# Moving the LoRA down-projection and the router into the first phase, with two extra PSUM banks for the products, and the state zeroing, first "other" load and phase boundary rearranged

A Trainium2 kernel in raw Bass for eight cores, reviewed for correctness before it was run.

## The reference

~~~python
import numpy as np
import jax
import jax.numpy as jnp
def _softmax(x, axis=-1):
    return jax.nn.softmax(x, axis=axis)
def _gelu(x):
    return jax.nn.gelu(x, approximate=True)
def _silu(x):
    return jax.nn.silu(x)
def _sigmoid(x):
    return jax.nn.sigmoid(x)
def _layernorm(x, axis=-1, eps=1e-5):
    m = jnp.mean(x, axis=axis, keepdims=True)
    v = jnp.var(x, axis=axis, keepdims=True)
    return (x - m) / jnp.sqrt(v + eps)
def _scatter_add(tgt, idx, src, axis=0):
    return tgt.at[idx].add(src)
def _segment_sum(src, seg, n):
    return jax.ops.segment_sum(src, seg, n)
kernel_name = 'mk_recurrent_d1_jaxref_4096_e75b58'
def setup_inputs(seed: int = 0):
    np.random.seed(seed)
    _w = jnp.asarray
    def _L0_attn_setup():
        import jax, jax.numpy as jnp
        import numpy as np
        HID = 4096
        H = 128
        P = 64
        N = 128
        G = 8
        K = 4
        CH = 128
        INTER = H * P
        CONV_DIM = INTER + 2 * G * N
        PROJ = INTER + CONV_DIM + H
        EPS = 1e-05
        def segsum(x):
            T = x.shape[-1]
            xe = jnp.repeat(x[..., None], T, axis=-1)
            strict = jnp.tril(jnp.ones((T, T), bool), -1)
            s = jnp.cumsum(jnp.where(strict, xe, 0.0), axis=-2)
            keep = jnp.tril(jnp.ones((T, T), bool), 0)
            return jnp.where(keep, s, -jnp.inf)
        def _mamba2(hidden_states, in_proj_w, conv_w, conv_b, dt_bias, A_log, D, norm_weight, out_proj_w):
            b, L, _ = hidden_states.shape
            nchunk = L // CH
            proj = hidden_states @ in_proj_w.T
            gate, hBC, dt = jnp.split(proj, [INTER, INTER + CONV_DIM], axis=-1)
            xp = jnp.pad(hBC.transpose(0, 2, 1), ((0, 0), (0, 0), (K - 1, 0)))
            xc = jax.lax.conv_general_dilated(xp, conv_w, (1,), 'VALID', feature_group_count=CONV_DIM, dimension_numbers=('NCW', 'OIW', 'NCW'))
            hBC = jax.nn.silu((xc + conv_b[None, :, None]).transpose(0, 2, 1))
            hs, Bx, Cx = jnp.split(hBC, [INTER, INTER + G * N], axis=-1)
            A = -jnp.exp(A_log)
            dt = jax.nn.softplus(dt + dt_bias)
            hs = hs.reshape(b, L, H, P)
            rep = H // G
            Bm = jnp.tile(Bx.reshape(b, L, G, N), (1, 1, rep, 1))
            Cm = jnp.tile(Cx.reshape(b, L, G, N), (1, 1, rep, 1))
            D_res = D[None, None, :, None] * hs
            X = (hs * dt[..., None]).reshape(b, nchunk, CH, H, P)
            A_dt = (A[None, None, :] * dt).reshape(b, nchunk, CH, H).transpose(0, 3, 1, 2)
            Bc = Bm.reshape(b, nchunk, CH, H, N)
            Cc = Cm.reshape(b, nchunk, CH, H, N)
            A_cs = jnp.cumsum(A_dt, axis=-1)
            Lmat = jnp.exp(segsum(A_dt))
            Gm = jnp.einsum('bclhn,bcshn->bclsh', Cc, Bc)
            M = Gm * Lmat.transpose(0, 2, 3, 4, 1)
            Y_diag = jnp.einsum('bclsh,bcshp->bclhp', M, X)
            decay_states = jnp.exp(A_cs[..., -1:] - A_cs)
            B_decay = Bc * decay_states.transpose(0, 2, 3, 1)[..., None]
            states = jnp.einsum('bclhn,bclhp->bchpn', B_decay, X)
            states = jnp.concatenate([jnp.zeros_like(states[:, :1]), states], axis=1)
            A_last = jnp.pad(A_cs[..., -1], ((0, 0), (0, 0), (1, 0)))
            decay_chunk = jnp.exp(segsum(A_last)).transpose(0, 3, 2, 1)
            new_states = jnp.einsum('bzjh,bzhpn->bjhpn', decay_chunk, states)
            prev_states = new_states[:, :-1]
            sdo = jnp.exp(A_cs).transpose(0, 2, 3, 1)
            Y_off = jnp.einsum('bclhn,bchpn->bclhp', Cc, prev_states) * sdo[..., None]
            y = (Y_diag + Y_off).reshape(b, L, H, P) + D_res
            scan_out = y.reshape(b, L, INTER)
            xg = scan_out * jax.nn.silu(gate)
            xr = xg.reshape(b, L, G, INTER // G)
            xr = xr * jax.lax.rsqrt(jnp.mean(xr * xr, axis=-1, keepdims=True) + EPS)
            normed = xr.reshape(b, L, INTER) * norm_weight
            return normed @ out_proj_w.T
        key = jax.random.key(seed)
        ks = jax.random.split(key, 6)
        b, L = (2, 2048)
        hidden_states = jax.random.normal(ks[0], (b, L, HID), jnp.float32)
        in_proj_w = jax.random.normal(ks[1], (PROJ, HID), jnp.float32) * HID ** (-0.5)
        conv_w = jax.random.normal(ks[2], (CONV_DIM, 1, K), jnp.float32) * 0.2
        conv_b = jax.random.normal(ks[3], (CONV_DIM,), jnp.float32) * 0.02
        dt_bias = jnp.ones((H,), jnp.float32)
        A_log = jnp.log(jnp.arange(1, H + 1, dtype=jnp.float32))
        D = jnp.ones((H,), jnp.float32)
        norm_weight = jnp.ones((INTER,), jnp.float32)
        out_proj_w = jax.random.normal(ks[4], (HID, INTER), jnp.float32) * INTER ** (-0.5)
        return dict(hidden_states=hidden_states, in_proj_w=in_proj_w, conv_w=conv_w, conv_b=conv_b, dt_bias=dt_bias, A_log=A_log, D=D, norm_weight=norm_weight, out_proj_w=out_proj_w)
    _L0_attn_in = _L0_attn_setup()
    def _L0_ffn_setup():
        import jax, jax.numpy as jnp
        import numpy as np
        IMAGE_START_POS = 34
        Q_START = IMAGE_START_POS + 576 + 1
        Q_END = -1
        LORA_ALPHA = 32
        LORA_RANK = 16
        SCALING = LORA_ALPHA / LORA_RANK
        key = jax.random.key(seed)
        ks = jax.random.split(key, 7)
        B_, S, D, O, E, R = (4, 2048, 4096, 4096, 8, LORA_RANK)
        s = 0.02
        return {'x': jax.random.normal(ks[0], (B_, S, D), jnp.float32), 'W': jax.random.normal(ks[1], (O, D), jnp.float32) * s, 'b': jax.random.normal(ks[2], (O,), jnp.float32) * s, 'A': jax.random.normal(ks[3], (E, R, D), jnp.float32) * s, 'B': jax.random.normal(ks[4], (E, O, R), jnp.float32) * s, 'router_W': jax.random.normal(ks[5], (E, D), jnp.float32) * s, 'router_b': jax.random.normal(ks[6], (E,), jnp.float32) * s}
    _L0_ffn_in = _L0_ffn_setup()
    _d = {
        "L0_attn_hidden_states": _L0_attn_in["hidden_states"],
        "L0_attn_in_proj_w": _L0_attn_in["in_proj_w"],
        "L0_attn_conv_w": _L0_attn_in["conv_w"],
        "L0_attn_conv_b": _L0_attn_in["conv_b"],
        "L0_attn_dt_bias": _L0_attn_in["dt_bias"],
        "L0_attn_A_log": _L0_attn_in["A_log"],
        "L0_attn_D": _L0_attn_in["D"],
        "L0_attn_norm_weight": _L0_attn_in["norm_weight"],
        "L0_attn_out_proj_w": _L0_attn_in["out_proj_w"],
        "L0_ffn_W": _L0_ffn_in["W"],
        "L0_ffn_b": _L0_ffn_in["b"],
        "L0_ffn_A": _L0_ffn_in["A"],
        "L0_ffn_B": _L0_ffn_in["B"],
        "L0_ffn_router_W": _L0_ffn_in["router_W"],
        "L0_ffn_router_b": _L0_ffn_in["router_b"],
    }
    _x0 = _d["L0_attn_hidden_states"]
    _d["L0_attn_hidden_states"] = jax.random.normal(jax.random.fold_in(jax.random.key(seed), 1), (4, 2048, 4096), dtype=_x0.dtype)
    del _x0
    return _d
def reference(L0_attn_hidden_states, L0_attn_in_proj_w, L0_attn_conv_w, L0_attn_conv_b, L0_attn_dt_bias, L0_attn_A_log, L0_attn_D, L0_attn_norm_weight, L0_attn_out_proj_w, L0_ffn_W, L0_ffn_b, L0_ffn_A, L0_ffn_B, L0_ffn_router_W, L0_ffn_router_b):
    def _L0_attn_ref(hidden_states, in_proj_w, conv_w, conv_b, dt_bias, A_log, D, norm_weight, out_proj_w):
        import jax, jax.numpy as jnp
        import numpy as np
        HID = 4096
        H = 128
        P = 64
        N = 128
        G = 8
        K = 4
        CH = 128
        INTER = H * P
        CONV_DIM = INTER + 2 * G * N
        PROJ = INTER + CONV_DIM + H
        EPS = 1e-05
        def segsum(x):
            T = x.shape[-1]
            xe = jnp.repeat(x[..., None], T, axis=-1)
            strict = jnp.tril(jnp.ones((T, T), bool), -1)
            s = jnp.cumsum(jnp.where(strict, xe, 0.0), axis=-2)
            keep = jnp.tril(jnp.ones((T, T), bool), 0)
            return jnp.where(keep, s, -jnp.inf)
        def _mamba2(hidden_states, in_proj_w, conv_w, conv_b, dt_bias, A_log, D, norm_weight, out_proj_w):
            b, L, _ = hidden_states.shape
            nchunk = L // CH
            proj = hidden_states @ in_proj_w.T
            gate, hBC, dt = jnp.split(proj, [INTER, INTER + CONV_DIM], axis=-1)
            xp = jnp.pad(hBC.transpose(0, 2, 1), ((0, 0), (0, 0), (K - 1, 0)))
            xc = jax.lax.conv_general_dilated(xp, conv_w, (1,), 'VALID', feature_group_count=CONV_DIM, dimension_numbers=('NCW', 'OIW', 'NCW'))
            hBC = jax.nn.silu((xc + conv_b[None, :, None]).transpose(0, 2, 1))
            hs, Bx, Cx = jnp.split(hBC, [INTER, INTER + G * N], axis=-1)
            A = -jnp.exp(A_log)
            dt = jax.nn.softplus(dt + dt_bias)
            hs = hs.reshape(b, L, H, P)
            rep = H // G
            Bm = jnp.tile(Bx.reshape(b, L, G, N), (1, 1, rep, 1))
            Cm = jnp.tile(Cx.reshape(b, L, G, N), (1, 1, rep, 1))
            D_res = D[None, None, :, None] * hs
            X = (hs * dt[..., None]).reshape(b, nchunk, CH, H, P)
            A_dt = (A[None, None, :] * dt).reshape(b, nchunk, CH, H).transpose(0, 3, 1, 2)
            Bc = Bm.reshape(b, nchunk, CH, H, N)
            Cc = Cm.reshape(b, nchunk, CH, H, N)
            A_cs = jnp.cumsum(A_dt, axis=-1)
            Lmat = jnp.exp(segsum(A_dt))
            Gm = jnp.einsum('bclhn,bcshn->bclsh', Cc, Bc)
            M = Gm * Lmat.transpose(0, 2, 3, 4, 1)
            Y_diag = jnp.einsum('bclsh,bcshp->bclhp', M, X)
            decay_states = jnp.exp(A_cs[..., -1:] - A_cs)
            B_decay = Bc * decay_states.transpose(0, 2, 3, 1)[..., None]
            states = jnp.einsum('bclhn,bclhp->bchpn', B_decay, X)
            states = jnp.concatenate([jnp.zeros_like(states[:, :1]), states], axis=1)
            A_last = jnp.pad(A_cs[..., -1], ((0, 0), (0, 0), (1, 0)))
            decay_chunk = jnp.exp(segsum(A_last)).transpose(0, 3, 2, 1)
            new_states = jnp.einsum('bzjh,bzhpn->bjhpn', decay_chunk, states)
            prev_states = new_states[:, :-1]
            sdo = jnp.exp(A_cs).transpose(0, 2, 3, 1)
            Y_off = jnp.einsum('bclhn,bchpn->bclhp', Cc, prev_states) * sdo[..., None]
            y = (Y_diag + Y_off).reshape(b, L, H, P) + D_res
            scan_out = y.reshape(b, L, INTER)
            xg = scan_out * jax.nn.silu(gate)
            xr = xg.reshape(b, L, G, INTER // G)
            xr = xr * jax.lax.rsqrt(jnp.mean(xr * xr, axis=-1, keepdims=True) + EPS)
            normed = xr.reshape(b, L, INTER) * norm_weight
            return normed @ out_proj_w.T
        return _mamba2(hidden_states, in_proj_w, conv_w, conv_b, dt_bias, A_log, D, norm_weight, out_proj_w)
    def _L0_ffn_ref(x, W, b, A, B, router_W, router_b):
        import jax, jax.numpy as jnp
        import numpy as np
        IMAGE_START_POS = 34
        Q_START = IMAGE_START_POS + 576 + 1
        Q_END = -1
        LORA_ALPHA = 32
        LORA_RANK = 16
        SCALING = LORA_ALPHA / LORA_RANK
        x_q = x[:, Q_START:Q_END, :]
        q = x_q.mean(axis=1)
        logits = q @ router_W.T + router_b
        routing = jax.nn.softmax(logits, axis=-1)
        base = x @ W.T + b
        t = jnp.einsum('bsd,erd->bser', x, A)
        lora = jnp.einsum('bser,eor,be->bso', t, B, routing) * SCALING
        return base + lora
    x = L0_attn_hidden_states
    xn = _layernorm(x, axis=-1)
    s = _L0_attn_ref(xn, L0_attn_in_proj_w, L0_attn_conv_w, L0_attn_conv_b, L0_attn_dt_bias, L0_attn_A_log, L0_attn_D, L0_attn_norm_weight, L0_attn_out_proj_w)
    g = _silu(_L0_ffn_ref(xn, L0_ffn_W, L0_ffn_b, L0_ffn_A, L0_ffn_B, L0_ffn_router_W, L0_ffn_router_b))
    x = x + s * g
    return x
~~~

## The kernel before

This version passed the check below.

Parts that the change does not touch are left out, as marked.

~~~python
import contextlib
import numpy as np
import ml_dtypes
import concourse.bass as bass
import concourse.mybir as mybir
from concourse.bass_utils import run_bass_kernel_spmd
F32 = mybir.dt.float32
BF16 = mybir.dt.bfloat16
AF = mybir.ActivationFunctionType
ALU = mybir.AluOpType
AX = mybir.AxisListType
HID = 4096
H = 128
G = 8
CH = 128
INTER = 8192
T = 1024
W = 1152
NCH = 8
NB = 64
EPS = 1e-5
SCALING = 2.0
QWIN = 1436.0
def look_back(b):
    return (0, 48, 64, 80, 80, 80, 80, 80)[b] if b < 8 else 104
class Queue:
    def __init__(self, st, nc, name):
        self.name = name
        self.sem = st.enter_context(nc.semaphore("s_" + name))
        self.n = 0
        self.todo = []
        self.passed = {}
    def wait(self, *toks):
        for tok in toks:
            if tok is None:
# ... lines 36 to 39 left out
            self.passed[id(sem)] = v
            self.todo.append(lambda e, s=sem, v=v: e.wait_ge(s, v))
    def op(self, fn, *toks):
        self.wait(*toks)
        self.n += 1
        self.todo.append(lambda e, f=fn, s=self.sem: f(e).then_inc(s, 1))
        return (self.sem, self.n)
    def mute(self, fn, *toks):
        self.wait(*toks)
        self.todo.append(lambda e, f=fn: f(e))
    def now(self):
        return (self.sem, self.n)
class Port:
    def __init__(self, st, nc, name):
        self.sem = st.enter_context(nc.semaphore("d_" + name))
        self.n = 0
    def go(self, q, out, in_, *toks):
        q.wait(*toks)
        self.n += 16
        q.todo.append(lambda e, o=out, i=in_, s=self.sem: e.dma_start(out=o, in_=i).then_inc(s, 16))
        return (self.sem, self.n)
    def now(self):
        return (self.sem, self.n)
def build_nc():
    nc = bass.Bass("TRN2", target_bir_lowering=False)
    def ext(name, shape, dt=F32):
        return nc.dram_tensor(name, shape, dt, kind="ExternalInput").ap()
    def scratch(name, shape, dt):
        return nc.dram_tensor(name, shape, dt, kind="Internal").ap()
# ... lines 69 to 92 left out
    outT = nc.dram_tensor("outT", [HID, T], F32, kind="ExternalOutput").ap()
    scr_G = scratch("scr_G", [G, 128, T], BF16)
    scr_B = scratch("scr_B", [G, 128, T], BF16)
    scr_C = scratch("scr_C", [G, 128, T], BF16)
    scr_acs = scratch("scr_acs", [128, T], F32)
    scr_el = scratch("scr_el", [128, 8], F32)
    scr_y = scratch("scr_y", [NB, 128, T], BF16)
    scr_n = scratch("scr_n", [NB, 128, T], BF16)
    scr_gg = scratch("scr_gg", [32, 128, T], BF16)
    scr_rt = scratch("scr_rt", [1, 8], F32)
    scr_n0 = scratch("scr_n0", [128, INTER], F32)
    scr_elf = scratch("scr_elf", [128, 2], F32)
    scr_eh = scratch("scr_eh", [1, 128], F32)
    st = contextlib.ExitStack()
    with st:
        SY = Queue(st, nc, "sync")
        GP = Queue(st, nc, "gpsimd")
        PE = Queue(st, nc, "tensor")
        V = Queue(st, nc, "vector")
        A = Queue(st, nc, "scalar")
        PORTS = []
        def port(name):
            p = Port(st, nc, name)
            PORTS.append(p)
            return p
        bank = [st.enter_context(nc.psum_tensor(f"bank{i}", [128, 512], F32)) for i in range(8)]
# ... lines 119 to 122 left out
        def const(name, cols, dt):
            size = cols * (2 if dt == BF16 else 4)
            off = top[0]
            top[0] = off + (size + 31) // 32 * 32
# ... lines 127 to 156 left out
        XZ = base + 6400
        assert top[0] <= XZ
        WZ = XZ + 32 * W * 2
        Z = WZ + 4 * 8192
# ... lines 161 to 179 left out
        dd = [at("dd0", T, F32, Z + 67104), at("dd1", T, F32, Z + 63008)]
        stb = at("stb", 1024, BF16, Z + 71200)
        y1 = at("y1", 512, F32, Z + 73248)
        yg = [at(f"yg{i}", 512, BF16, Z + 75296 + 1024 * i) for i in range(2)]
# ... lines 184 to 187 left out
        bfl = at("bfl", HID, BF16, Z + 91680)
        rwt_sb = at("rwt_sb", 256, F32, Z + 28672)
        hmask_sb = at("hmask_sb", 128, F32, Z + 29696)
        xt = [at(f"xt{i}", HID, F32, o) for i, o in enumerate((Z + 58912, Z + 75296, Z))]
        hbc1 = at("hbc1", 1155, F32, Z + 30720)
        xh = [at("xh0", HID, BF16, Z + 91680), at("xh1", HID, BF16, Z + 16384)]
        dtr = at("dtr", W, F32, Z + 54304)
        acs = at("acs", W, F32, Z + 79904)
        dtmp = at("dtmp", W, F32, Z + 84512)
        dec = at("dec", 1024, F32, Z + 24576)
        gst = [at(f"gst{i}", 512, BF16, Z + 16384 + 1024 * i) for i in range(4)]
        t2 = at("t2", T, BF16, Z + 20480)
        NR1 = 27
        zer = at("zer", 128, F32, Z + 30208)
        btst = at("btst", T, BF16, Z + 50720)
        gstg = [at("gstg0", 512, BF16, Z + 52768), at("gstg1", 512, BF16, Z + 35360)]
        FZ = Z + 16384
        sF = at("sF", INTER, F32, FZ)
        xnF = at("xnF", 32 * 259, BF16, FZ + 32768)
        xnF3 = xnF[:, :].rearrange("p (k t) -> p k t", k=32)
        F0 = FZ + 32768 + 16576
# ... lines 209 to 230 left out
        wo = [at("wo0", 8192, BF16, Z), at("wo1", 8192, BF16, WZ + 16384), at("wo2", 8192, BF16, WZ)]
        pxt = [port(f"xt{i}") for i in range(3)]
        x_ld = {ti: pxt[ti].go(SY, xt[ti][:, :], x_win[ti * 128:(ti + 1) * 128, :]) for ti in range(2)}
        pc = port("consts")
        pc.go(SY, ident_sb[:, :], ident)
        i_ld = pc.go(SY, qm_sb[:, :], qmask)
        x_ld[2] = pxt[2].go(SY, xt[2][:, :], x_win[256:384, :])
        pk = port("consts2")
        for dst, src in [(dtb_sb, dt_bias), (identf_sb, identf), (convw_sb, convw), (convb_sb, convb),
                         (alog_sb, a_log), (hmask_sb, hmask), (cmask_sb, cmask), (rwt_sb, rwt),
                         (d_sb, d_col), (nw_sb, nw_col), (fb_sb, ffn_bias)]:
            pk.go(GP, dst[:, :], src, x_ld[1])
        pk.go(GP, half_sb[0:1, :], half_in)
        c_ld = pk.go(GP, rb_sb[0:1, :], router_b)
        V.op(lambda e: e.memset(beps[:, :], EPS))
        V.op(lambda e: e.memset(bone[:, :], 1.0))
        V.op(lambda e: e.memset(ones_sb[:, :], 1.0))
        c_v = V.op(lambda e: e.memset(zer[:, :], 0.0))
        slabs = [w_in_s[144]]
        for g in range(8):
            slabs += [w_in_s[128 + g], w_in_s[136 + g]]
        for b in range(NB):
            slabs += [w_in_s[64 + b], w_in_s[b]]
        slabs.append(a_s)
        slabs += [w_ffn_s[o] for o in range(32)]
        pw = [port(f"w{i}") for i in range(4)]
        w_ld = []
        w_free = {}
        group_free = [None, None]
        groups = [0]
        def load_slab():
            i = len(w_ld)
            if i >= len(slabs):
                return
            w_ld.append(pw[i % 4].go(GP, wr[i % 4][:, :], slabs[i], w_free.get(i - 4)))
        for _ in range(3):
            load_slab()
        done = [0]
        def product(i, c0, n, toks=(), extra=None):
            p = groups[0] % 2
            groups[0] += 1
            pb = bank[p]
            wsb = wr[i % 4]
            PE.wait(w_ld[i], group_free[p], *toks)
            for k in range(32):
                last = k == 31 and extra is None
                f = lambda e, k=k, last=last: e.matmul(
                    pb[:, 0:n], wsb[:, k * 128:(k + 1) * 128], xn[:, k * W + c0:k * W + c0 + n],
                    start=(k == 0), stop=last, skip_group_check=True)
                if last:
                    tok = PE.op(f)
                else:
                    PE.mute(f)
                if k % 8 == 7 and k != 31:
                    yield
            if extra is not None:
                tok = extra(pb)
            return p, pb, tok
        def slab(cols, take, extra=None):
            i = done[0]
            done[0] += 1
            for ci, (c0, n) in enumerate(cols):
                p, pb, tok = yield from product(
                    i, c0, n, extra=None if extra is None else lambda pb, ci=ci: extra(pb, ci))
                if ci == len(cols) - 1:
# ... lines 296 to 299 left out
        THIRDS = [(0, 384), (384, 384), (768, 384)]
# ... lines 301 to 303 left out
        CTHIRDS = [(125, 259), (384, 384), (768, 384)]
        HALVES = [(128, 512), (640, 512)]
        xt_free = [None, None, None]
        xh_free = [None, None]
        def stats(n, xb, ld):
            i = n % 2
            V.wait(ld, c_v)
            for j in range(8):
                s = V.op(lambda e, j=j: e.bn_stats(bst[i][:, j * 6:(j + 1) * 6],
# ... lines 313 to 327 left out
        def q_sum(i, s, col):
            PE.wait(s, i_ld)
            for k in range(32):
                f = lambda e, k=k, first=(qn[0] == 0): e.matmul(
# ... lines 332 to 346 left out
        def transpose_tile(ti, s):
            i = ti % 2
            PE.wait(s, i_ld)
            for kb in range(4):
                pbf = bank[2 + kb][:, :].bitcast(BF16)
                PE.wait(tr_free[kb])
                for j in range(8):
                    k = kb * 8 + j
# ... lines 355 to 359 left out
        dt_ev = []
        def take_dt(ci, pb, tok):
            t = A.op(lambda e: e.activation(dtr[:, ci * 384:(ci + 1) * 384], pb[:, 0:384], AF.Identity,
                                            bias=dtb_sb[:, 0:1]), tok, c_ld)
# ... lines 364 to 368 left out
        def take_hbc(cols, key, u, c00=None):
            c00 = cols[0][0] if c00 is None else c00
            def take(ci, pb, tok):
                c0, n = cols[ci]
                t = A.op(lambda e: e.activation(hb[u][:, 3 + c0 - c00:3 + c0 - c00 + n], pb[:, 0:n], AF.Copy),
# ... lines 374 to 378 left out
        later = []
        def first_piece(si, ci):
            cols, take = first[si]
            gen = product(si, *cols[ci], toks=tuple(tr_free))
# ... lines 383 to 397 left out
        for ti in range(9):
            xb = ti % 3
            if ti > 2:
                x_ld[ti] = pxt[xb].go(SY, xt[xb][:, :], x_win[ti * 128:(ti + 1) * 128, :], xt_free[xb])
            s = stats(ti, xb, x_ld[ti])
            if ti > 0:
                tr = list(tr_free)
                for kb in (0, 2):
                    dst = xn3[:, kb * 8:(kb + 1) * 8, (ti - 1) * 128:ti * 128]
# ... lines 407 to 409 left out
            if ti > 0:
                for kb in (1, 3):
                    dst = xn3[:, kb * 8:(kb + 1) * 8, (ti - 1) * 128:ti * 128]
                    src = bank[2 + kb][:, :].bitcast(BF16).rearrange("p (k t) -> p k t", k=8)
                    tr_free[kb] = A.op(lambda e, dst=dst, src=src: e.activation(dst, src, AF.Copy), tr_tok[kb])
            first_take()
            transpose_tile(ti, s)
            if ti >= 3:
                first_piece(ti % 3, ti // 3 - 1)
            if ti == 3:
                load_slab()
        evict_tile(8)
        first_take()
        for si in (1, 2, 0):
            first_piece(si, 2)
            first_take()
        for _ in range(3):
            load_slab()
        done[0] = 3
        conv_free = [None]
        def conv(cf, n, dst, ev, free, u=0, sh=0):
            w = convw_sb[:, cf * 4:cf * 4 + 4]
            src = hb[u]
            s = V.op(lambda e: e.tensor_scalar(cacc[:, 0:n], src[:, sh:sh + n], w[:, 0:1], None, ALU.mult),
                     ev, conv_free[0], pad[0], c_ld)
            for k in (1, 2, 3):
                s = V.op(lambda e, k=k: e.scalar_tensor_tensor(cacc[:, 0:n], src[:, sh + k:sh + k + n],
                                                               w[:, k:k + 1], cacc[:, 0:n],
                                                               ALU.mult, ALU.add), s)
            hb_free[u] = s
            s = A.op(lambda e: e.activation(dst, cacc[:, 0:n], AF.Silu, bias=convb_sb[:, cf:cf + 1]),
                     s, *free)
            conv_free[0] = s
# ... lines 443 to 450 left out
        s = A.op(lambda e: e.activation(dtmp[:, :], dtmp[:, :], AF.Exp), s)
        dl = A.op(lambda e: e.activation(dtmp[:, :], dtmp[:, :], AF.Ln, bias=bone[:, 0:1]), s)
        acol_tok = V.op(lambda e: e.tensor_scalar(acol_sb[:, :], acol_sb[:, :], -1.0, None, ALU.mult), acol_tok)
        s = V.op(lambda e: e.scalar_tensor_tensor(dtr[:, :], dtr[:, :], 0.0, dtmp[:, :], ALU.max, ALU.add), dl)
        s = V.op(lambda e: e.tensor_tensor(dtr[:, 0:128], dtr[:, 0:128], hmask_sb[:, :], ALU.mult), s, c_ld)
        dt_tok = s
        s = V.op(lambda e: e.tensor_scalar(dtmp[:, :], dtr[:, :], acol_sb[:, 0:1], None, ALU.mult), s, acol_tok)
        for c in range(9):
            acs_tok = V.op(lambda e, c=c: e.tensor_tensor_scan(
                acs[:, c * 128:(c + 1) * 128], ones_sb[:, :], dtmp[:, c * 128:(c + 1) * 128], 0.0,
                ALU.mult, ALU.add), s)
        pacs, pel, pz = port("acs"), port("el"), port("zero")
        acs_st = pacs.go(SY, scr_acs, acs[:, 128:W], acs_tok)
        for j in range(8):
            s = A.op(lambda e, j=j: e.activation(dec[:, j * 128:(j + 1) * 128], acs[:, j * 128:(j + 1) * 128],
                                                 AF.Exp, scale=-1.0, bias=acs[:, j * 128 + 127:j * 128 + 128]),
                     acs_tok)
        dec_tok = V.op(lambda e: e.tensor_tensor(dec[:, :], dec[:, :], dtr[:, 0:1024], ALU.mult), s)
        el_tok = A.op(lambda e: e.activation(
            el_sb[:, :], acs[:, 128:W].rearrange("h (c l) -> h c l", l=128)[:, :, 127], AF.Exp), acs_tok)
        eh_tok = A.op(lambda e: e.activation(eh_sb[:, :], acs[:, 127:128], AF.Exp), acs_tok)
        el_st = pel.go(SY, scr_el, el_sb[:, :], el_tok)
        eal_ld = pel.go(SY, eal[:, :], scr_el.rearrange("h c -> (h c)").rearrange("(o f) -> o f", o=1)
                        .broadcast_to((128, 1024)), el_st, *own_ln)
        z_st = pz.go(SY, scr_n0.rearrange("n (j c) -> n j c", j=64),
                     zer[:, :].rearrange("n (o c) -> n o c", o=1).broadcast_to((128, 64, 128)), c_v)
        tb_free = [None, None]
        fl = {}
        def tables(src, off, dst, neg, rdy):
            for hf in range(2):
                p = 3 + hf
                PE.wait(rdy, tb_free[hf], tr_free[hf + 1])
                for j in range(4):
                    c = hf * 4 + j
                    f = lambda e, j=j, c=c, p=p: e.transpose(
                        bank[p][:, j * 128:(j + 1) * 128], src[:, off + c * 128:off + (c + 1) * 128],
                        identf_sb[:, :])
                    tok = PE.op(f) if j == 3 else PE.mute(f)
                d_ = dst[:, hf * 512:(hf + 1) * 512]
                if neg:
                    tb_free[hf] = V.op(lambda e, d_=d_, p=p: e.tensor_scalar(d_, bank[p][:, :], -1.0, None,
                                                                             ALU.mult), tok)
                else:
                    tb_free[hf] = V.op(lambda e, d_=d_, p=p: e.tensor_copy(d_, bank[p][:, :]), tok)
            fl["dt_pe"] = tok
        def window_flag():
            tok = PE.op(lambda e: e.matmul(bank[6][0:1, 0:128], acs[:, 127:128], identf_sb[:, :], start=True,
                                           stop=True, skip_group_check=True), acs_tok, c_ld, g_free[1])
            s = V.op(lambda e: e.tensor_reduce(fl_sb[0:1, 0:1], bank[6][0:1, 0:128], axis=AX.X, op=ALU.max), tok)
            g_free[1] = s
            s = V.op(lambda e: e.tensor_scalar(fl_sb[0:1, 1:2], fl_sb[0:1, 0:1], -106.0, None, ALU.is_gt), s)
            fl["tok"] = V.op(lambda e: e.tensor_tensor(flag[0:1, :], fl_sb[0:1, 1:2], half_sb[0:1, :], ALU.mult), s)
            fl["pe"] = tok
        pBt, pGt, pCt = port("Bt"), [port("Gt0"), port("Gt1")], port("Ct")
        bc = {"b": None, "g0": None, "g1": None, "c": None, "bt": tr_free[0], "b_pe": None, "bt_pe": None}
        bc["c"] = pCt.go(SY, scr_C[0], cf_[:, 0:T], c_tok[0])
        g_free = [tr_free[3], None]
        oth = list(range(8))
        pending, loaded = [], []
        def other_load():
            ti = oth.pop(0)
            xb = ti % 2
            ld = pxt[xb].go(SY, xt[xb][:, :], x_oth[ti * 128:(ti + 1) * 128, :], xt_free[xb],
                            *((fl["dt_pe"], fl["pe"], acs_st, eh_tok, el_tok) if xb == 1 else ()))
            loaded.append((10 + ti, xb, ld))
        def other_stats():
            n, xb, ld = loaded.pop(0)
            pending.append((n, xb, ld, stats(n, xb, ld)))
        def other_norm():
            n, xb, ld, s = pending.pop(0)
            s = normalize(n, xb, ld, s)
            pending.append((n, s))
        def other_sum():
            n, s = pending.pop(0)
            xh_free[n % 2] = q_sum(n % 2, s, 8 + n - 10)
        def b_tokens(g):
            pbf = bank[2][:, :].bitcast(BF16)
            PE.wait(b_tok[0], bc["bt"])
            for j in range(8):
                f = lambda e, j=j: e.transpose(pbf[:, j * 128:(j + 1) * 128], bf[:, j * 128:(j + 1) * 128],
                                               ident_sb[:, :])
                tok = PE.op(f) if j == 7 else PE.mute(f)
            bc["bt"] = V.op(lambda e: e.tensor_copy(btst[:, :], pbf), tok, bc["b"])
            bc["b"] = pBt.go(SY, scr_B[g], btst[:, :], bc["bt"])
        def g_products(g):
            PE.wait(c_tok[0], b_tok[0])
            for hf in range(2):
                p = 5 + hf
                PE.wait(g_free[hf])
                for j in range(4):
                    c = hf * 4 + j
                    f = lambda e, c=c, j=j, p=p: e.matmul(
                        bank[p][:, j * 128:(j + 1) * 128], bf[:, 128 + c * 128:256 + c * 128],
                        cf_[:, c * 128:(c + 1) * 128], start=True, stop=True, skip_group_check=True)
                    tok = PE.op(f) if j == 3 else PE.mute(f)
                g_free[hf] = V.op(lambda e, hf=hf, p=p: e.tensor_tensor(
                    gstg[hf][:, :].rearrange("s (c l) -> s c l", c=4),
                    bank[p][:, :].rearrange("s (c l) -> s c l", c=4),
                    cmask_sb[:, :].rearrange("s (o l) -> s o l", o=1).broadcast_to((128, 4, 128)),
                    ALU.mult), tok, bc["g%d" % hf])
                bc["g%d" % hf] = pGt[hf].go(SY, scr_G[g][:, hf * 512:(hf + 1) * 512], gstg[hf][:, :], g_free[hf])
            bc["b_pe"] = tok
        side = {}
        step = [0]
        def put(at_step, fn, *args):
            side.setdefault(at_step, []).append((fn, args))
        def run(gen):
            for _ in gen:
                for fn, args in side.pop(step[0], []):
                    fn(*args)
                step[0] += 1
        put(2, b_tokens, 0)
        put(5, g_products, 0)
        put(9, tables, dtr, 128, dtT, False, dt_tok)
        put(13, tables, acs, 128, nacs, True, acs_tok)
        put(15, tables, dec, 0, decT, False, dec_tok)
        put(17, window_flag)
        for g in range(1, 8):
            s0 = 24 * (g - 1)
            put(s0 + 20, b_tokens, g)
            if g < 7:
                put(s0 + 32, g_products, g)
        other_load()
        put(6, other_stats)
        put(9, other_norm)
        put(14, other_sum)
        for j in range(7):
            put(22 + 20 * j, other_load)
            put(35 + 20 * j, other_stats)
            put(38 + 20 * j, other_norm)
            put(43 + 20 * j, other_sum)
        for g in range(1, 8):
            c0 = look_back(g)
            run(slab(ranges(c0), take_hbc(ranges(c0), "B%d" % g, 0, 0)))
            b_tok[0] = conv(64 + g, W - c0, bf[:, c0:W], hb_ev["B%d" % g], (bc["b_pe"],), 0, c0)
            run(slab(CTHIRDS, take_hbc(CTHIRDS, "C%d" % g, 1)))
            c_tok[0] = conv(72 + g, T, cf_[:, 0:T], hb_ev["C%d" % g], (bc["b_pe"], bc["c"]), 1, 3)
            bc["c"] = pCt.go(SY, scr_C[g], cf_[:, 0:T], c_tok[0])
        g_products(7)
        bc_all = [bc["b"], bc["g0"], bc["g1"], bc["c"]]
        for left in sorted(side):
            for fn, args in side.pop(left):
                fn(*args)
        q_pe = PE.now()
        flag_tok = fl["tok"]
        s = V.op(lambda e: e.tensor_copy(q_sb[:, :], bank[7][:, 0:32]), q_pe)
        PE.wait(s, c_ld)
        for k in range(32):
            f = lambda e, k=k: e.matmul(bank[7][0:1, 64:72], q_sb[:, k:k + 1], rwt_sb[:, k * 8:(k + 1) * 8],
                                        start=(k == 0), stop=(k == 31), skip_group_check=True)
            tok = PE.op(f) if k == 31 else PE.mute(f)
        s = V.op(lambda e: e.scalar_tensor_tensor(rt_sb[0:1, :], bank[7][0:1, 64:72], 1.0 / QWIN, rb_sb[0:1, :],
                                                  ALU.mult, ALU.add), tok)
        s = V.op(lambda e: e.tensor_reduce(rm_sb[0:1, 0:1], rt_sb[0:1, :], axis=AX.X, op=ALU.max), s)
        s = V.op(lambda e: e.tensor_scalar(rm_sb[0:1, 0:1], rm_sb[0:1, 0:1], -1.0, None, ALU.mult), s)
        s = A.op(lambda e: e.activation(rt_sb[0:1, :], rt_sb[0:1, :], AF.Exp, bias=rm_sb[0:1, 0:1]), s)
        s = V.op(lambda e: e.reduce_sum(rm_sb[0:1, 1:2], rt_sb[0:1, :], axis=AX.X), s)
        s = V.op(lambda e: e.reciprocal(rm_sb[0:1, 2:3], rm_sb[0:1, 1:2]), s)
        s = V.op(lambda e: e.tensor_scalar(rt_sb[0:1, :], rt_sb[0:1, :], rm_sb[0:1, 2:3], SCALING,
                                           ALU.mult, ALU.mult), s)
        prt = port("rt")
        rt_st = prt.go(SY, scr_rt, rt_sb[0:1, :], s)
        for r in range(8):
            rc_ld = prt.go(SY, rc_sb[16 * r:16 * (r + 1), 0:1], scr_rt[0:1, r:r + 1].broadcast_to((16, 1)), rt_st)
        first_part = [V.now(), A.now(), PE.now(), *bc_all, eal_ld, acs_st, z_st, pxt[0].now(), pxt[1].now()]
        for q in (V, A, PE, SY):
            q.wait(*first_part)
        FS, FG, FP, FV, FA = (Queue(st, nc, "f_" + n) for n in ("sync", "gpsimd", "tensor", "vector", "scalar"))
        last = [None]
        def step_of(q, fn):
            last[0] = q.op(fn, last[0])
        def move(p, q, out, in_):
            last[0] = p.go(q, out, in_, last[0])
        def run_of(fns):
            for fn in fns[:-1]:
                FP.mute(fn, last[0])
            step_of(FP, fns[-1])
        fx, fw, fe = Port(st, nc, "f_x"), Port(st, nc, "f_w"), Port(st, nc, "f_e")
        def slab_of(w):
            move(fw, FG, wF[:, :], w)
            run_of([lambda e, k=k: e.matmul(bank[0][:, 0:259], wF[:, k * 128:(k + 1) * 128],
                                            xnF[:, k * 259:(k + 1) * 259], start=(k == 0), stop=(k == 31),
                                            skip_group_check=True) for k in range(32)])
        def conv_of(cf):
            w = convw_sb[:, cf * 4:cf * 4 + 4]
            step_of(FA, lambda e: e.activation(hbF[:, :], bank[0][:, 0:259], AF.Copy))
            step_of(FV, lambda e: e.tensor_scalar(caF[:, :], hbF[:, 0:256], w[:, 0:1], None, ALU.mult))
            for k in (1, 2, 3):
# ... lines 639 to 645 left out
        for ps in range(4):
# ... lines 647 to 697 left out
            for b in range(NB):
# ... lines 699 to 705 left out
                run_of([lambda e, c=c, b=b: e.matmul(
                    bank[3][:, c * 128:(c + 1) * 128], btF[:, ((b % 8) * 2 + c) * 128:((b % 8) * 2 + c + 1) * 128],
                    xdF[:, c * 128:(c + 1) * 128], start=True, stop=True, skip_group_check=True) for c in range(2)])
                for c in range(2):
                    for h in range(2):
                        step_of(FV, lambda e, b=b, c=c, h=h: e.scalar_tensor_tensor(
                            sF[:, b * 128 + h * 64:b * 128 + h * 64 + 64], sF[:, b * 128 + h * 64:b * 128 + h * 64 + 64],
                            ebF[:, (2 * b + h) * 2 + c:(2 * b + h) * 2 + c + 1],
                            bank[3][:, c * 128 + h * 64:c * 128 + h * 64 + 64], ALU.mult, ALU.add))
        move(fe, FS, scr_eh.rearrange("o h -> (o h)").rearrange("(h o) -> h o", o=1), eh_sb[:, :])
        move(fe, FS, ehF[:, :], scr_eh.broadcast_to((128, 128)))
        step_of(FV, lambda e: e.tensor_tensor(
            sF[:, :].rearrange("n (h p) -> n h p", p=64), sF[:, :].rearrange("n (h p) -> n h p", p=64),
            ehF[:, :].rearrange("n (h o) -> n h o", o=1).broadcast_to((128, 128, 64)), ALU.mult))
        move(fe, FS, scr_n0, sF[:, :])
        for q in (FS, FG, FP, FV, FA):
            q.wait(last[0])
        def where_flagged(q, fq):
            q.wait(flag_tok)
            def body(e):
                r = e.value_load(flag[0:1, 0:1])
                with e.If(r > 0):
                    for f in fq.todo:
                        f(e)
            q.todo.append(body)
        SY.wait(eh_tok, z_st)
        for q, fq in ((SY, FS), (GP, FG), (PE, FP), (V, FV), (A, FA)):
            where_flagged(q, fq)
        for old in hsT:
            V.op(lambda e, old=old: e.memset(old[:, 0:104], 0.0))
        pad[0] = V.op(lambda e: e.memset(hbc[:, 0:107], 0.0))
        hb_free[0] = pad[0]
        plb = port("lbc")
        pg = [[port(f"gcb{i}{j}") for j in range(3)] for i in range(2)]
        pyg = [port("yg0"), port("yg1")]
        pnl = [port("nl0"), port("nl1")]
        pns = [port("ns0"), port("ns1")]
        pn0 = [port("n00"), port("n01")]
        hs_tok = [None] * NB
        gate_tok = [[None, None] for _ in range(NB)]
        tk = {"y_pe": [None, None], "csdo": None, "em_v": None, "hs_use": [None, None], "gate_use": [None, None],
              "xt_free": None, "st_free": [None, None], "y_free": [None, None], "stb": [None, None],
              "sq_v": None, "acc_pe": None, "yg_a": [None, None], "yg_st": {}, "norm_st": {}, "rstd": None,
              "rstd_use": None, "acc": None, "gcb_use": [None, None], "ss_free": None, "stt_a": [None, None],
              "lbc_ld": None}
        gcb_ld = {}
        def issue_gcb(b):
            i, g = b % 2, b % 8
            gcb_ld[b] = [pg[i][j].go(SY, gcb[i][j][:, :], src[g], tk["gcb_use"][i])
                         for j, src in enumerate((scr_G, scr_C, scr_B))]
            gcb_ld[b].append(pn0[i].go(SY, n0[i][:, :], scr_n0[:, b * 128:(b + 1) * 128], z_st, tk["gcb_use"][i]))
        def issue_lbc(b):
            tk["lbc_ld"] = plb.go(SY, lbc[:, :], scr_acs[2 * b:2 * b + 2, :].rearrange("h t -> (h t)")
                                  .rearrange("(o f) -> o f", o=1).broadcast_to((128, 2048)), tk["csdo"])
        def main_block(b):
            c0 = look_back(b)
            cols = ranges(c0)
            yield from slab(cols, take_hbc(cols, b, 0, 0))
            hs_tok[b] = conv(b, W - c0, hsT[b % 2][:, c0:W], hb_ev[b], (tk["hs_use"][b % 2],), 0, c0)
            def take_gate(ci, pb, tok):
                t = A.op(lambda e: e.activation(gsil[b % 2][:, ci * 512:(ci + 1) * 512], pb[:, :], AF.Silu),
                         tok, tk["gate_use"][b % 2])
                gate_tok[b][ci] = t
                return t
            yield from slab(HALVES, take_gate)
        def side_exp(b):
            V.wait(tk["lbc_ld"], *tk["y_pe"], *tk["stt_a"])
            for h in range(2):
                for c in range(8):
# ... lines 775 to 781 left out
        def side_x(b, part):
            i = b % 2
            pbf = bank[2][:, :].bitcast(BF16)
            lo, n = (0, 5) if part == 0 else (5, 4)
            PE.wait(hs_tok[b], tk["xt_free"])
            for j in range(n):
                f = lambda e, j=j: e.transpose(pbf[:, j * 128:(j + 1) * 128],
# ... lines 789 to 805 left out
        def side_states(b, part):
            i = b % 2
            PE.wait(tk["xdec1"], gcb_ld[b][2], tk["st_free"][part])
            for j in range(4):
                c = part * 4 + j
# ... lines 811 to 813 left out
                tok = PE.op(f) if j == 3 else PE.mute(f)
            V.wait(tok, tk["stt_a"][part], tk["e0"])
            for j in range(4):
                k = part * 4 + j
# ... lines 818 to 846 left out
        def side_y(b, part):
            pb = bank[5 + part]
            PE.wait(tk["em_v"], tk["csdo"], tk["xdt%d" % part], tk["stb"][part], tk["y_free"][part])
            for j in range(4):
                c = part * 4 + j
# ... lines 852 to 915 left out
        SPB = 20
        for b in range(NB):
            s0 = (b + 1) * SPB
            put(s0 - 18, issue_gcb, b)
            put(s0 - 11, issue_lbc, b)
# ... lines 921 to 929 left out
            put(s0 + 15, side_post, b, 1)
        for r in range(8):
            s0 = (8 * r + 9) * SPB
            put(s0 + 1, side_ss, 0)
            put(s0 + 3, side_ss, 1)
            for c in range(8):
                gap = SPB if r < 7 else 4
                put(s0 + gap * c + (4 if r < 7 else 10), norm_load, 8 * r + c)
                put(s0 + gap * c + 16, side_norm, 8 * r + c)
        gate_st = {}
        pgst = [port(f"gst{i}") for i in range(4)]
        def ffn():
            pbfl = port("bfl")
            bfl_ld = pbfl.go(GP, bfl[:, :], b_flat, *first_part)
            tt = []
            def take_t(ci, pb, tok):
                t = V.op(lambda e: e.tensor_scalar(t2[:, ci * 512:(ci + 1) * 512], pb[:, :], rc_sb[:, 0:1],
                                                   None, ALU.mult), tok, rc_ld, tk["gcb_use"][0])
                tt.append(t)
                return t
            yield from slab(HALVES, take_t)
            for o in range(32):
                def extra(pb, ci, o=o):
                    return PE.op(lambda e: e.matmul(pb[:, :], bfl[:, o * 128:(o + 1) * 128],
                                                    t2[:, ci * 512:(ci + 1) * 512], start=False, stop=True,
                                                    skip_group_check=True), bfl_ld, *tt)
                def take(ci, pb, tok, o=o):
                    j = (2 * o + ci) % 4
                    t = A.op(lambda e: e.activation(gst[j][:, :], pb[:, :], AF.Silu, bias=fb_sb[:, o:o + 1]),
                             tok, pgst[j].now(), tk["gcb_use"][0])
                    gate_st[(o, ci)] = pgst[j].go(A, scr_gg[o][:, ci * 512:(ci + 1) * 512], gst[j][:, :], t)
                    return t
                yield from slab(HALVES, take, extra=extra)
        for b in range(NB):
            run(main_block(b))
        started = False
        NP = 9
        p1 = [port(f"nr1{j}") for j in range(3)]
        p2 = [port(f"nr2{j}") for j in range(4)]
        p3 = port("nr3")
        pwo = [port(f"wo{i}") for i in range(3)]
        wo_ld = {}
        n1, n2 = [], []
        nslab = len(slabs)
        for _ in ffn():
            for fn, args in side.pop(step[0], []):
                fn(*args)
            step[0] += 1
            if not started and not side:
                started = True
                zone_done = [V.now(), A.now(), PE.now(), *tk["norm_st"].values()]
# ... lines 981 to 1010 left out
        fetch(1)
        def part(o, hf, p, ks, wait):
            pb = bank[p]
            PE.wait(wo_ld[o], *wait)
            tok = None
            for k in ks:
                if k % NP == 0:
                    PE.wait((n1 + n2 + [n3])[k // NP])
                f = lambda e, k=k: e.matmul(pb[:, :], wo[o % 3][:, k * 128:(k + 1) * 128], nrm(k, hf * 512, 512),
                                            start=(k == 0), stop=(k == 63), skip_group_check=True)
# ... lines 1021 to 1044 left out
        for o in range(32):
# ... lines 1046 to 1055 left out
            if o + 2 < 32:
                fetch(o + 2)
        SY.wait(*[p.now() for p in PORTS], V.now(), A.now(), PE.now())
        blk = st.enter_context(nc.Block())
        @blk.sync
# ... lines 1061 to 1080 left out
def stage_inputs(inputs, n_cores=8):
# ... lines 1082 to 1088 left out
    D = np.asarray(inputs["L0_attn_D"], f32)
# ... lines 1090 to 1160 left out
~~~

## The change

The change keeps TensorE busy across the end of the first phase. The router runs as a side job, the last `g_products` is hidden under the LoRA slab, which now comes right after the B and C slabs, and banks 3 and 4 join the rotation of product banks from `g == 2` on. The unscaled LoRA product is parked in DRAM (`scr_t`), reloaded near the end of the main blocks and scaled into `t2` before the FFN begins. TensorE then crosses into the main blocks after waiting only for VectorE, while the zero state is written in eight small DMAs and the first other tile is fetched earlier.

~~~diff
--- before.py
+++ after.py
@@ -99,8 +99,9 @@
     scr_y = scratch("scr_y", [NB, 128, T], BF16)
     scr_n = scratch("scr_n", [NB, 128, T], BF16)
     scr_gg = scratch("scr_gg", [32, 128, T], BF16)
     scr_rt = scratch("scr_rt", [1, 8], F32)
+    scr_t = scratch("scr_t", [128, T], F32)
     scr_n0 = scratch("scr_n0", [128, INTER], F32)
     scr_elf = scratch("scr_elf", [128, 2], F32)
     scr_eh = scratch("scr_eh", [1, 128], F32)
     st = contextlib.ExitStack()
@@ -195,8 +196,9 @@
         acs = at("acs", W, F32, Z + 79904)
         dtmp = at("dtmp", W, F32, Z + 84512)
         dec = at("dec", 1024, F32, Z + 24576)
         gst = [at(f"gst{i}", 512, BF16, Z + 16384 + 1024 * i) for i in range(4)]
+        t1 = at("t1", T, F32, Z + 16384)
         t2 = at("t2", T, BF16, Z + 20480)
         NR1 = 27
         zer = at("zer", 128, F32, Z + 30208)
         btst = at("btst", T, BF16, Z + 50720)
@@ -248,17 +250,18 @@
         c_v = V.op(lambda e: e.memset(zer[:, :], 0.0))
         slabs = [w_in_s[144]]
         for g in range(8):
             slabs += [w_in_s[128 + g], w_in_s[136 + g]]
+        slabs.append(a_s)
         for b in range(NB):
             slabs += [w_in_s[64 + b], w_in_s[b]]
-        slabs.append(a_s)
         slabs += [w_ffn_s[o] for o in range(32)]
         pw = [port(f"w{i}") for i in range(4)]
         w_ld = []
         w_free = {}
-        group_free = [None, None]
+        group_free = {0: None, 1: None}
         groups = [0]
+        mains = [0, 1]
         def load_slab():
             i = len(w_ld)
             if i >= len(slabs):
                 return
@@ -266,9 +269,9 @@
         for _ in range(3):
             load_slab()
         done = [0]
         def product(i, c0, n, toks=(), extra=None):
-            p = groups[0] % 2
+            p = mains[groups[0] % len(mains)]
             groups[0] += 1
             pb = bank[p]
             wsb = wr[i % 4]
             PE.wait(w_ld[i], group_free[p], *toks)
@@ -417,8 +420,9 @@
             if ti >= 3:
                 first_piece(ti % 3, ti // 3 - 1)
             if ti == 3:
                 load_slab()
+        oth_ld = pxt[0].go(SY, xt[0][:, :], x_oth[0:128, :], xt_free[0])
         evict_tile(8)
         first_take()
         for si in (1, 2, 0):
             first_piece(si, 2)
@@ -471,10 +475,8 @@
         eh_tok = A.op(lambda e: e.activation(eh_sb[:, :], acs[:, 127:128], AF.Exp), acs_tok)
         el_st = pel.go(SY, scr_el, el_sb[:, :], el_tok)
         eal_ld = pel.go(SY, eal[:, :], scr_el.rearrange("h c -> (h c)").rearrange("(o f) -> o f", o=1)
                         .broadcast_to((128, 1024)), el_st, *own_ln)
-        z_st = pz.go(SY, scr_n0.rearrange("n (j c) -> n j c", j=64),
-                     zer[:, :].rearrange("n (o c) -> n o c", o=1).broadcast_to((128, 64, 128)), c_v)
         tb_free = [None, None]
         fl = {}
         def tables(src, off, dst, neg, rdy):
             for hf in range(2):
@@ -500,14 +502,14 @@
             g_free[1] = s
             s = V.op(lambda e: e.tensor_scalar(fl_sb[0:1, 1:2], fl_sb[0:1, 0:1], -106.0, None, ALU.is_gt), s)
             fl["tok"] = V.op(lambda e: e.tensor_tensor(flag[0:1, :], fl_sb[0:1, 1:2], half_sb[0:1, :], ALU.mult), s)
             fl["pe"] = tok
-        pBt, pGt, pCt = port("Bt"), [port("Gt0"), port("Gt1")], port("Ct")
+        pBt, pGt, pCt, ptl = port("Bt"), [port("Gt0"), port("Gt1")], port("Ct"), port("tl")
         bc = {"b": None, "g0": None, "g1": None, "c": None, "bt": tr_free[0], "b_pe": None, "bt_pe": None}
         bc["c"] = pCt.go(SY, scr_C[0], cf_[:, 0:T], c_tok[0])
         g_free = [tr_free[3], None]
-        oth = list(range(8))
-        pending, loaded = [], []
+        oth = list(range(1, 8))
+        pending, loaded = [], [(10, 0, oth_ld)]
         def other_load():
             ti = oth.pop(0)
             xb = ti % 2
             ld = pxt[xb].go(SY, xt[xb][:, :], x_oth[ti * 128:(ti + 1) * 128, :], xt_free[xb],
@@ -549,8 +551,33 @@
                     cmask_sb[:, :].rearrange("s (o l) -> s o l", o=1).broadcast_to((128, 4, 128)),
                     ALU.mult), tok, bc["g%d" % hf])
                 bc["g%d" % hf] = pGt[hf].go(SY, scr_G[g][:, hf * 512:(hf + 1) * 512], gstg[hf][:, :], g_free[hf])
             bc["b_pe"] = tok
+        def router():
+            s = V.op(lambda e: e.tensor_copy(q_sb[:, :], bank[7][:, 0:32]), PE.now())
+            PE.wait(s, c_ld)
+            for k in range(32):
+                f = lambda e, k=k: e.matmul(bank[7][0:1, 64:72], q_sb[:, k:k + 1], rwt_sb[:, k * 8:(k + 1) * 8],
+                                            start=(k == 0), stop=(k == 31), skip_group_check=True)
+                tok = PE.op(f) if k == 31 else PE.mute(f)
+            s = V.op(lambda e: e.scalar_tensor_tensor(rt_sb[0:1, :], bank[7][0:1, 64:72], 1.0 / QWIN, rb_sb[0:1, :],
+                                                      ALU.mult, ALU.add), tok)
+            s = V.op(lambda e: e.tensor_reduce(rm_sb[0:1, 0:1], rt_sb[0:1, :], axis=AX.X, op=ALU.max), s)
+            s = V.op(lambda e: e.tensor_scalar(rm_sb[0:1, 0:1], rm_sb[0:1, 0:1], -1.0, None, ALU.mult), s)
+            s = A.op(lambda e: e.activation(rt_sb[0:1, :], rt_sb[0:1, :], AF.Exp, bias=rm_sb[0:1, 0:1]), s)
+            s = V.op(lambda e: e.reduce_sum(rm_sb[0:1, 1:2], rt_sb[0:1, :], axis=AX.X), s)
+            s = V.op(lambda e: e.reciprocal(rm_sb[0:1, 2:3], rm_sb[0:1, 1:2]), s)
+            s = V.op(lambda e: e.tensor_scalar(rt_sb[0:1, :], rt_sb[0:1, :], rm_sb[0:1, 2:3], SCALING,
+                                               ALU.mult, ALU.mult), s)
+            prt = port("rt")
+            rt_st = prt.go(SY, scr_rt, rt_sb[0:1, :], s)
+            for r in range(8):
+                rt["rc_ld"] = prt.go(SY, rc_sb[16 * r:16 * (r + 1), 0:1],
+                                     scr_rt[0:1, r:r + 1].broadcast_to((16, 1)), rt_st)
+        rt = {}
+        def zero_state(j):
+            pz.go(SY, scr_n0[:, j * 1024:(j + 1) * 1024].rearrange("n (j c) -> n j c", j=8),
+                  zer[:, :].rearrange("n (o c) -> n o c", o=1).broadcast_to((128, 8, 128)), c_v)
         side = {}
         step = [0]
         def put(at_step, fn, *args):
             side.setdefault(at_step, []).append((fn, args))
@@ -569,52 +596,42 @@
             s0 = 24 * (g - 1)
             put(s0 + 20, b_tokens, g)
             if g < 7:
                 put(s0 + 32, g_products, g)
-        other_load()
         put(6, other_stats)
         put(9, other_norm)
-        put(14, other_sum)
+        put(17, other_sum)
         for j in range(7):
             put(22 + 20 * j, other_load)
             put(35 + 20 * j, other_stats)
             put(38 + 20 * j, other_norm)
-            put(43 + 20 * j, other_sum)
+            put(46 + 20 * j, other_sum)
+        for j in range(8):
+            put(30 + 12 * j, zero_state, j)
+        put(167, router)
+        put(173, g_products, 7)
         for g in range(1, 8):
+            if g == 2:
+                mains += [3, 4]
+                group_free[3], group_free[4] = tb_free
             c0 = look_back(g)
             run(slab(ranges(c0), take_hbc(ranges(c0), "B%d" % g, 0, 0)))
             b_tok[0] = conv(64 + g, W - c0, bf[:, c0:W], hb_ev["B%d" % g], (bc["b_pe"],), 0, c0)
             run(slab(CTHIRDS, take_hbc(CTHIRDS, "C%d" % g, 1)))
             c_tok[0] = conv(72 + g, T, cf_[:, 0:T], hb_ev["C%d" % g], (bc["b_pe"], bc["c"]), 1, 3)
             bc["c"] = pCt.go(SY, scr_C[g], cf_[:, 0:T], c_tok[0])
-        g_products(7)
-        bc_all = [bc["b"], bc["g0"], bc["g1"], bc["c"]]
-        for left in sorted(side):
-            for fn, args in side.pop(left):
-                fn(*args)
-        q_pe = PE.now()
+        def take_lora(ci, pb, tok):
+            t = A.op(lambda e: e.activation(hbc[:, ci * 512:(ci + 1) * 512], pb[:, :], AF.Copy), tok, hb_free[0])
+            bc["t%d" % ci] = ptl.go(SY, scr_t[:, ci * 512:(ci + 1) * 512], hbc[:, ci * 512:(ci + 1) * 512], t)
+            return t
+        run(slab(HALVES, take_lora))
+        assert not side
+        del mains[2:]
+        bc_all = [bc["b"], bc["g0"], bc["g1"], bc["c"], bc["t1"]]
         flag_tok = fl["tok"]
-        s = V.op(lambda e: e.tensor_copy(q_sb[:, :], bank[7][:, 0:32]), q_pe)
-        PE.wait(s, c_ld)
-        for k in range(32):
-            f = lambda e, k=k: e.matmul(bank[7][0:1, 64:72], q_sb[:, k:k + 1], rwt_sb[:, k * 8:(k + 1) * 8],
-                                        start=(k == 0), stop=(k == 31), skip_group_check=True)
-            tok = PE.op(f) if k == 31 else PE.mute(f)
-        s = V.op(lambda e: e.scalar_tensor_tensor(rt_sb[0:1, :], bank[7][0:1, 64:72], 1.0 / QWIN, rb_sb[0:1, :],
-                                                  ALU.mult, ALU.add), tok)
-        s = V.op(lambda e: e.tensor_reduce(rm_sb[0:1, 0:1], rt_sb[0:1, :], axis=AX.X, op=ALU.max), s)
-        s = V.op(lambda e: e.tensor_scalar(rm_sb[0:1, 0:1], rm_sb[0:1, 0:1], -1.0, None, ALU.mult), s)
-        s = A.op(lambda e: e.activation(rt_sb[0:1, :], rt_sb[0:1, :], AF.Exp, bias=rm_sb[0:1, 0:1]), s)
-        s = V.op(lambda e: e.reduce_sum(rm_sb[0:1, 1:2], rt_sb[0:1, :], axis=AX.X), s)
-        s = V.op(lambda e: e.reciprocal(rm_sb[0:1, 2:3], rm_sb[0:1, 1:2]), s)
-        s = V.op(lambda e: e.tensor_scalar(rt_sb[0:1, :], rt_sb[0:1, :], rm_sb[0:1, 2:3], SCALING,
-                                           ALU.mult, ALU.mult), s)
-        prt = port("rt")
-        rt_st = prt.go(SY, scr_rt, rt_sb[0:1, :], s)
-        for r in range(8):
-            rc_ld = prt.go(SY, rc_sb[16 * r:16 * (r + 1), 0:1], scr_rt[0:1, r:r + 1].broadcast_to((16, 1)), rt_st)
-        first_part = [V.now(), A.now(), PE.now(), *bc_all, eal_ld, acs_st, z_st, pxt[0].now(), pxt[1].now()]
-        for q in (V, A, PE, SY):
+        first_part = [V.now(), A.now(), PE.now(), *bc_all, eal_ld, acs_st, pz.now(), pxt[0].now(), pxt[1].now()]
+        PE.wait(V.now())
+        for q in (V, A, SY):
             q.wait(*first_part)
         FS, FG, FP, FV, FA = (Queue(st, nc, "f_" + n) for n in ("sync", "gpsimd", "tensor", "vector", "scalar"))
         last = [None]
         def step_of(q, fn):
@@ -727,8 +744,9 @@
                 with e.If(r > 0):
                     for f in fq.todo:
                         f(e)
             q.todo.append(body)
+        z_st = pz.now()
         SY.wait(eh_tok, z_st)
         for q, fq in ((SY, FS), (GP, FG), (PE, FP), (V, FV), (A, FA)):
             where_flagged(q, fq)
         for old in hsT:
@@ -743,9 +761,9 @@
         pn0 = [port("n00"), port("n01")]
         hs_tok = [None] * NB
         gate_tok = [[None, None] for _ in range(NB)]
         tk = {"y_pe": [None, None], "csdo": None, "em_v": None, "hs_use": [None, None], "gate_use": [None, None],
-              "xt_free": None, "st_free": [None, None], "y_free": [None, None], "stb": [None, None],
+              "xt_free": None, "st_free": [group_free[3], group_free[4]], "y_free": [None, None], "stb": [None, None],
               "sq_v": None, "acc_pe": None, "yg_a": [None, None], "yg_st": {}, "norm_st": {}, "rstd": None,
               "rstd_use": None, "acc": None, "gcb_use": [None, None], "ss_free": None, "stt_a": [None, None],
               "lbc_ld": None}
         gcb_ld = {}
@@ -935,25 +953,25 @@
             for c in range(8):
                 gap = SPB if r < 7 else 4
                 put(s0 + gap * c + (4 if r < 7 else 10), norm_load, 8 * r + c)
                 put(s0 + gap * c + 16, side_norm, 8 * r + c)
+        def lora_load():
+            tk["t1"] = ptl.go(SY, t1[:, :], scr_t, bc["t1"], tk["gcb_use"][0])
+        def lora_scale():
+            tk["t2"] = V.op(lambda e: e.tensor_scalar(t2[:, :], t1[:, :], rc_sb[:, 0:1], None, ALU.mult),
+                            tk["t1"], rt["rc_ld"])
+        put(63 * SPB + 14, lora_load)
+        put(63 * SPB + 19, lora_scale)
         gate_st = {}
         pgst = [port(f"gst{i}") for i in range(4)]
         def ffn():
             pbfl = port("bfl")
             bfl_ld = pbfl.go(GP, bfl[:, :], b_flat, *first_part)
-            tt = []
-            def take_t(ci, pb, tok):
-                t = V.op(lambda e: e.tensor_scalar(t2[:, ci * 512:(ci + 1) * 512], pb[:, :], rc_sb[:, 0:1],
-                                                   None, ALU.mult), tok, rc_ld, tk["gcb_use"][0])
-                tt.append(t)
-                return t
-            yield from slab(HALVES, take_t)
             for o in range(32):
                 def extra(pb, ci, o=o):
                     return PE.op(lambda e: e.matmul(pb[:, :], bfl[:, o * 128:(o + 1) * 128],
                                                     t2[:, ci * 512:(ci + 1) * 512], start=False, stop=True,
-                                                    skip_group_check=True), bfl_ld, *tt)
+                                                    skip_group_check=True), bfl_ld, tk["t2"])
                 def take(ci, pb, tok, o=o):
                     j = (2 * o + ci) % 4
                     t = A.op(lambda e: e.activation(gst[j][:, :], pb[:, :], AF.Silu, bias=fb_sb[:, o:o + 1]),
                              tok, pgst[j].now(), tk["gcb_use"][0])
~~~

## The check

The check is the build for the chip, then a run in the instruction-level simulator with its race detector on. The run must end, and the outputs must be finite and agree with the reference within bounds. The ways it can end:

A. it passes
B. a data race: two accesses to the same memory (SBUF, PSUM or DRAM) that nothing orders, a PSUM bank conflict among them
C. a semaphore race: a wait that different increments can meet, or an increment or clear that is not ordered with a wait and can change what the wait sees
D. deadlock or hang: instructions wait on each other for ever, whether the build finds the cycle, the simulator stops, or the run times out
E. NaN or inf turns up in an output or on the way
F. wrong values: finite, but they differ from the reference by more than the check allows
G. a read of memory that was never written or still holds another tile's data, or an access out of bounds
H. the build refuses the kernel: no space, an operand or instruction that the hardware rules do not allow, or a check of the builder such as low-precision accumulation
I. the chip stops the program with an error

## The review, before the run

**Step counts.** `product` yields three times and `slab` appears to yield once more after `take`. That makes 24 steps per g, matching `s0 = 24 * (g - 1)`, and 20 per main block, matching `SPB`.
- g = 1..7 fill steps 0–167 and the LoRA slab fills 168–175.
- The latest side jobs are `b_tokens` 164, `other_sum` 166, `router` 167 and `g_products(7)` 173, so `assert not side` holds.
- C7's conv is issued before step 168, so `g_products(7)` sees the right `c_tok`.
- `lora_scale` sits at 63·20+19 = 1279, the last main-block step. `tk["t2"]` is therefore set before `extra` reads it.

**Slab order.** `done[0]` reaches 17 after the C7 slab. `a_s` is now entry 17 of `slabs`, so weights and consumers agree.

**Banks 3 and 4 as product banks.** The last `tables` runs at step 15 and the banks join at step 24, with `group_free[3], group_free[4] = tb_free`. `tables` itself waited for `tr_free[1]` and `tr_free[2]`. `b_tokens` uses bank 2, `g_products` 5 and 6, `q_sum` and the router 7, so nothing else touches 3 and 4. `st_free` starts from `group_free[3]` and `group_free[4]`, and `side_states` waits for it.

**Weaker phase wait, `PE.wait(V.now())`.** TensorE writes only PSUM.
- Banks 2, 5, 6 and 7 are last read by VectorE: the `btst` copy, the `gstg` multiply and the router.
- Banks 0 and 1 are guarded by `group_free`; 3 and 4 by `st_free`.
- V, A and SY still wait for all of `first_part`, PE included, so SBUF reuse is ordered. GP's `bfl` load waits for it too.
- The flagged branch is a serial chain.

**`hbc` as LoRA staging.** ScalarE waits for `hb_free[0]`, the last read by B7's conv. The store waits for the activation. `bc["t1"]` is 32 on `ptl`, the sum of both stores, and it is in `first_part`. The later memset of `hbc[:, 0:107]` therefore follows the stores, and block 0 overwrites the remaining columns.

**`t1` over `gst`.** Both occupy Z+16384..20480. ScalarE writes `gst` after `tok`, and that matmul waited for `tk["t2"]`, so `t1` has been read by then. `t2` starts at Z+20480 and does not overlap `t1`.

**`lora_load` at step 1274.** It overwrites what appears to be `gcb[0]`, last used by block 62 (s0 = 1260), so it runs at s0+14. It needs `tk["gcb_use"][0]` already set for block 62. The assignment is not shown. `issue_lbc` for the next block runs at s0+9 and waits for `csdo`, which puts the G and C reads earlier. B is read in `side_states`, ahead of `side_y`, and `side_post` part 1 is at s0+15. A job on step 1274 itself runs first, because it was put earlier. This place deserves the least trust.

**Early other tile.** `oth_ld` waits for `xt_free[0]`, tile 6's release. That was the only explicit wait before. `dtr` ends at Z+58912, exactly where `xt0` begins; `acs` and `dtmp` lie in `xt1`. `loaded` starts with (10, 0), and seven loads follow for tiles 1–7.

**`pending` order.** Each `other_sum` (46+20j) comes before the next `other_stats` (55+20j), so the pops match.

**Zero state.** Eight DMAs cover 8·1024 columns. `pz.now()` is 128 in both `first_part` and `z_st`, and both are taken after step 114. `zer` at Z+30208 overlaps no visible first-phase buffer.

**Router.** All q sums precede it. Its `start=True` in bank 7 follows the copy of q, and `rc_ld` waits for the port's full count.

**Deadlock.** Every wait names a token created earlier in program order, so no cycle can form.

**Numerics.** `t1` keeps fp32 until the same bf16 rounding, so values should be unchanged.

**Leftover build risk.** `group_free` is now a dict; an unseen line that unpacks it as a list would break the build.

A 86%, B 5%, C 1%, D 1%, E 1%, F 2%, G 1%, H 3%, I 0%.
Forecast: A

## The result

The version passed the check. It also gave the right result on a Trainium2 chip.

## Why

Nothing failed and no earlier try is shown. The simulator run with its race detector, plus the chip run, are the evidence that the orderings hold on the paths they took; the code shows how.

**TensorE crosses the phase boundary early.** `PE.wait(V.now())` replaces a wait on everything. TensorE writes only PSUM, so what it could overwrite too early is PSUM alone; the operands it reads keep their own waits, such as `w_ld[i]`.
- Banks 2, 5, 6 and 7 were last read by VectorE: the `btst` copy (2), the `gstg` multiply (5 and 6, after the flag reduce at step 17) and the router (7).
- Product banks carry their own token: `PE.wait(w_ld[i], group_free[p], *toks)`.
- SBUF reuse runs the other way: V, A and SY still wait for `first_part`, which holds `PE.now()`.

**Banks 3 and 4.** They held the `tables` transposes, the last at step 15. Six products of four steps make 24 steps per g, so `if g == 2` joins them at step 24, and `group_free[3], group_free[4] = tb_free` passes on the last VectorE reads. On leaving, `"st_free": [group_free[3], group_free[4]]` makes `side_states` wait for the last readers. TensorE no longer waits for `A.now()` at the boundary, so this token states the order at the bank itself. The same wait also names `gcb_ld[b][2]`, a load that SY issues after `first_part`, which holds `A.now()`, so that order would be covered indirectly even with `None`.

**LoRA staging.** The activation into `hbc` waits for `hb_free[0]`, the last read by B7's conv. Both stores use `ptl`, so `bc["t1"]` is 32 and needs both DMAs in full. `bc["t0"]`, 16, would not have covered the second half, and increments from the two transfers could have met it together. `bc["t1"]` is in `first_part`, so the later memset and activations into `hbc` follow the stores.

**Step placement.** `other_sum` ends at 166 and `router` runs at 167. The router's matmul into bank 7 has `start=True`. The Trainium skill, page "PSUM — Partial Sum Buffer", says this clears the accumulate bits of the whole bank in the quadrants written. A q sum issued after it would have overwritten in those quadrants instead of adding, with no error. `put(173, g_products, 7)` falls inside the LoRA slab, steps 168 to 175, after C7's conv set `c_tok[0]`. At 167 it would have run before that conv was queued and used the token and data of C6.

**`t1` and `t2`.** `lora_load` waits for `bc["t1"]` and `tk["gcb_use"][0]`. `lora_scale` waits for the load and for `rt["rc_ld"]`. `extra` waits for `tk["t2"]`, so `gst`, which shares bytes with `t1`, is written only after `t1` was read. `lora_scale` is on step 1279, the last main-block step, so the token exists when `extra` reads it.

**Zero state.** Eight DMAs of 1024 columns fill `scr_n0`. The last is at step 114, and `z_st = pz.now()` is taken later, with 128 counted.

**Numerics.** The product is copied in fp32, stored in fp32 and rounded to bf16 once, in the scaling to `t2`, as before.

**Not settled.** The setter of `tk["gcb_use"][0]` is left out, so that block 62's token is already there at step 1274 rests on the clean runs. It is not shown whether the flagged branch was taken. Its first steps are left out, so what orders its first matmul into `bank[0]` after ScalarE's last LoRA read is open. No timing was shown.

## On a chip

The Trainium skill's page "PSUM — Partial Sum Buffer" says that two engines on one bank and quadrant at once raise an error and can return wrong data, and that bank bits persist from earlier kernels, so relative timing and prior state matter on a chip. This version also gave the right result on a Trainium2 chip. Whether that run took the flagged branch is not shown, and nothing shown covers other inputs.

## The review in hindsight

The forecast was right. The step that decided it was splitting the weaker `PE.wait(V.now())` by bank: VectorE reads 2, 5, 6 and 7, while 0, 1, 3 and 4 carry tokens. The step counts, 24 per g and 1279 for `lora_scale`, then settled the order of the tokens whose setters are printed.

There is one real gap. "The flagged branch is a serial chain" orders the branch's steps among themselves, but not its first matmul into `bank[0]` against ScalarE's LoRA reads. TensorE used to wait for `A.now()` there and no longer does. The answer depends on whether some step of the chain before that matmul runs on V, A or SY, which waited for `first_part`, and those lines are left out.

The review named the `gcb_use` timing as the least trusted place and said that the assignment was not shown. The passing runs support its inference, but the printed code does not prove it.

## What to carry to other kernels

When a wait on everything is narrowed to one engine, list what the waiting engine reads and writes, name the last writer of each operand and the last reader of each bank, and find the token that still covers each. When banks join or leave a rotation, carry their last-reader tokens both in and out. When side jobs are moved to numbered steps, count the steps and check that each token a job reads has been set by then, and that an accumulation has ended before another `start=True` in its bank and quadrants. Two DMAs on one semaphore are both known to be done only at the full sum of their increments.
